# A change to a kernel

A Trainium2 kernel in raw Bass. Each change is traced through the code before it is run; then its result is given, and at the end why.

## The inputs

From the reference program:

~~~python
kernel_name = 'mk_adj_resnorm_d4_adj_r2_2de0ff'
~~~

The reference program's inputs, by name, type and shape:

~~~text
x: float32 [8, 1024, 128]
adj: float32 [1024, 1024]
L0_gnn_W: float32 [128, 128]
L0_gnn_b_lin: float32 [128]
L0_gnn_b: float32 [128]
L1_gnn_W1: float32 [128, 256]
L1_gnn_W2: float32 [256, 512]
L1_gnn_W3: float32 [512, 128]
L2_gnn_W1: float32 [256, 128]
L2_gnn_b1: float32 [256]
L2_gnn_g1: float32 [256]
L2_gnn_be1: float32 [256]
L2_gnn_W2: float32 [128, 256]
L2_gnn_b2: float32 [128]
L2_gnn_g2: float32 [128]
L2_gnn_be2: float32 [128]
L3_gnn_W: float32 [128, 384]
~~~

## The kernel

This version passes the check below. Parts that the changes do not touch are left out, as marked.

~~~python
from contextlib import ExitStack
import concourse.bass as bass
import concourse.mybir as mybir
F32 = mybir.dt.float32
F32R = mybir.dt.float32r
BF16 = mybir.dt.bfloat16
ALU = mybir.AluOpType
ACT = mybir.ActivationFunctionType
AX = mybir.AxisListType
P = 128
NB = 8
N = 1024
NT = N // P
C = 128
BANK = 512
HALVES = N // BANK
BC = NT * C
# ... lines 18 to 20 left out
def as_f32(ap):
    return ap.bitcast(F32)
class Mem:
# ... lines 24 to 27 left out
    def ps(self, name, shape, dt=F32):
        return self.ctx.enter_context(self.nc.psum_tensor(f"{self.tag}_{name}", shape, dt))
# ... lines 30 to 33 left out
def setup(nc, x, adj, keep):
    with ExitStack() as ctx:
# ... lines 36 to 46 left out
        def _(sp):
            for t in range(NT):
                sp.dma_start(a_f[:, t, :], adj[t * P:(t + 1) * P, :]).then_inc(adj_in[t], 16)
# ... lines 50 to 52 left out
            sp.wait_ge(x_in, 16 * NB)
        @block.gpsimd
        def _(pool):
            nc.gpsimd.memset(keep.ident[:], 0.0).then_inc(zeroed, 1)
# ... lines 57 to 60 left out
        def _(dve):
            dve.wait_ge(ident_done, 1)
            nc.vector.tensor_copy(keep.ident_b[:], keep.ident[:]).then_inc(ident_cast, 1)
            for t in range(NT):
                dve.wait_ge(adj_in[t], 16)
                nc.vector.tensor_tensor(a2[:, t, :], a_f[:, t, :], a_f[:, t, :], ALU.mult).then_inc(a2_done, 1)
                nc.vector.tensor_scalar(keep.neg_a[:, t, :], a_f[:, t, :], -1.0, None, ALU.mult).then_inc(a_done, 1)
# ... lines 68 to 79 left out
        def _(act):
            for mt in range(NT):
                act.wait_ge(tr_done, mt + 1)
                nc.scalar.copy(keep.a2t[:, mt, :], pt[:, mt % 4, :]).then_inc(ev_done, 1)
class RowNorm:
# ... lines 85 to 93 left out
    def wait_slot(self, eng, n):
        eng.wait_ge(self.normed, n + 1)
    def wait_done(self, eng, n):
        eng.wait_ge(self.normed, n + 3)
    def vector(self, nc, dve, y, n, slot):
        for t in range(self.width):
            nc.vector.bn_stats(self.stats[:, slot, t, :], y[:, t, :]).then_inc(self.own, 1)
        for t in range(self.width):
            dve.wait_ge(self.own, n * self.width + t + 1)
            dve.sem_inc(self.passed, 1)
            nc.vector.bn_aggr(self.mv[:, slot, t, :], self.stats[:, slot, t, :]).then_inc(self.mv_ready, 1)
# ... lines 105 to 110 left out
    def pool(self, nc, pool, y, out, n, slot):
# ... lines 112 to 114 left out
        nc.gpsimd.tensor_tensor(self.ve[:, slot, :], var, self.consts[:, 0, :], ALU.add).then_inc(self.pool_own, 1)
        nc.gpsimd.tensor_tensor(y, y, mean[:, :, None].broadcast_to(shape), ALU.subtract).then_inc(self.pool_own, 1)
        pool.wait_ge(self.pool_own, 2 + 3 * n + 2)
        nc.gpsimd.tensor_tensor(self.rstd[:, slot, :], self.ve[:, slot, :], self.consts[:, 1, :], ALU.pow).then_inc(self.pool_own, 1)
        pool.wait_ge(self.pool_own, 2 + 3 * n + 3)
        pool.sem_inc(self.pool_passed, 1)
        nc.gpsimd.tensor_tensor(out, y, self.rstd[:, slot, :, None].broadcast_to(shape), ALU.mult).then_inc(self.normed, 1)
def over_graphs(eng, ahead, behind, step):
    def where(b, par):
        def at(d):
            return (b + d, (par + d) % 2) if not isinstance(b, int) or 0 <= b + d < NB else None
# ... lines 126 to 135 left out
def walk(eng, steps, lead, tail, step):
    def where(b, par, first, last):
        def at(k):
            if k < 0:
                return None if first else (b - 1, 1 - par, k + steps)
            if k >= steps:
                return None if last else (b + 1, 1 - par, k - steps)
            return b, par, k
        return at
    def graph(b, par, first=False, last=False):
        for st in range(steps):
            step(where(b, par, first, last), st)
    for st in range(-lead, 0):
        step(where(0, 0, True, False), st)
    graph(0, 0, first=True)
    with eng.Fori(0, NB // 2 - 1) as r:
        graph(2 * r + 1, 1)
        graph(2 * r + 2, 0)
    graph(NB - 1, 1, last=True)
    for st in range(steps, steps + tail):
        step(where(NB - 1, 1, False, True), st)
# ... lines 157 to 165 stand in the diff
        bl = m.sb("bl", [P, 1])
        bo = m.sb("bo", [P, C])
        xc = m.sb("xc", [P, BC])
        xb = m.sb("xb", [P, 2, NT, C])
        xT = m.sb("xT", [P, N])
        hT = m.sb("hT", [P, N])
        hT_hi = [m.sb(f"hT_hi{k}", [P, N], F32R) for k in range(2)]
        hT_lo = [m.sb(f"hT_lo{k}", [P, N], F32R) for k in range(2)]
        h_n = [m.sb(f"h_n{k}", [P, NT, C]) for k in range(2)]
        t_s = m.sb("t_s", [P, 4, N])
        e_s = m.sb("e_s", [P, 4, N])
        rmin = m.sb("rmin", [P, STEPS])
        rsum, rinv = m.sb("rsum", [P, NT]), m.sb("rinv", [P, NT])
        et = [m.sb(f"et{k}", [P, NT, PW]) for k in range(2)]
        oT = m.sb("oT", [P, 2, PW])
        y = m.sb("y", [P, 2, 2, C])
# ... lines 182 to 193 stand in the diff
            eng.wait_ge(s[name], count + CREDIT.get(name, 0))
        def free(eng, name, use):
            eng.wait_ge(s[name], use + 1)
        @block.sync
        def _(sp):
            sp.dma_start(w_f[:], W).then_inc(w_in, 16)
            sp.dma_start(bl[:], b_lin.rearrange("(p o) -> p o", o=1)).then_inc(w_in, 16)
            sp.dma_start(bo[:], b_out.rearrange("(o c) -> o c", o=1).broadcast_to([P, C])).then_inc(w_in, 16)
        @block.tensor
        def _(pe):
            def prepare(b, par, j):
                kind, n = divmod(j, 2)
                if j == 0:
# ... lines 207 to 216 stand in the diff
                        last = nc.tensor.transpose(pX[:, cols], xc[:, (4 * n + t) * P:(4 * n + t + 1) * P], keep.ident[:])
                    elif kind == 2:
                        last = nc.tensor.transpose(pX[:, cols], hT[:, (4 * n + t) * P:(4 * n + t + 1) * P], keep.ident[:])
                if kind == 1:
                    last = nc.tensor.matmul(pX[:], w_f[:], xT[:, n * BANK:(n + 1) * BANK], start=True, stop=True)
                last.then_inc(s["x_ps"], 1)
            def turn(b, par, st):
                pe.wait_ge(s["e_done"], b * STEPS + st + 1)
                for k in range(2):
                    free(pe, f"et_done{k}", b * STEPS + st)
                    for j in range(4):
                        last = nc.tensor.transpose(pE[k][:, j * P:(j + 1) * P], e_s[:, st % 4, (4 * k + j) * P:(4 * k + j + 1) * P],
                                                   keep.ident[:])
# ... lines 230 to 236 stand in the diff
                    for n, (l, r) in enumerate(((hi, hi), (hi, lo), (lo, hi))):
                        last = nc.tensor.matmul(pS[st % 2][:, k, :], l[:, st * P:(st + 1) * P], r[:, k * BANK:(k + 1) * BANK],
                                                start=n == 0, stop=n == 2)
                last.then_inc(s["s_ps"], 1)
            def attend(b, par, ib, tiles):
                if 0 in tiles:
# ... lines 243 to 277 stand in the diff
        def _(act):
# ... lines 279 to 285 stand in the diff
                    nc.scalar.activation(hT[:, part], pX[:], ACT.Identity, bias=bl[:]).then_inc(s["hT_done"], 1)
                    act.wait_ge(s["hT_done"], b * HALVES + n + 1)
                    nc.scalar.copy(hT_hi[par][:, part], hT[:, part]).then_inc(s["hi_done"], 1)
                else:
                    nc.scalar.copy(h_n[par][:, 4 * n:4 * n + 4, :].rearrange("p t c -> p (t c)"), pX[:]).then_inc(s["x_left"], 1)
            def exponential(b, par, st):
                act.wait_ge(s["l_done"], b * STEPS + st + 1)
                nc.scalar.activation(e_s[:, st % 4, :], e_s[:, st % 4, :], ACT.Exp, bias=rmin[:, st:st + 1], scale=-1.0,
                                     accum_out=rsum[:, st:st + 1]).then_inc(s["e_done"], 1)
            def evacuate(b, par, st):
                if st % 2 == 0:
                    free(act, "v_ps", b * PAIRS + st // 2)
                for k in range(2):
                    done(act, f"et_ps{k}", b * STEPS + st + 1)
                    nc.scalar.copy(et[st // 2 % 2][:, 4 * k:4 * k + 4, (st % 2) * P:(st % 2 + 1) * P],
                                   pE[k][:].rearrange("p (j i) -> p j i", i=P)).then_inc(s[f"et_done{k}"], 1)
# ... lines 302 to 319 stand in the diff
        def _(pool):
            for name, n in CREDIT.items():
                for _ in range(n):
                    pool.sem_inc(s[name], 1)
            norm.pool_init(nc, pool)
# ... lines 325 to 331 stand in the diff
                pool.wait_ge(s["x_cur"], b + 1)
                if not first:
                    free(pool, "y_done", (b - 1) * PAIRS)
                nc.gpsimd.tensor_tensor(xb[:, par], xc[:].rearrange("p (t c) -> p t c", c=C),
                                        bo[:, None, :].broadcast_to([P, NT, C]), ALU.add).then_inc(s["xb_done"], 1)
            def step(at, st):
# ... lines 338 to 349 left out
        def _(dve):
            def prepare(b, par, j):
                kind, n = divmod(j, 2)
                if kind == 1:
                    part = slice(n * BANK, (n + 1) * BANK)
                    dve.wait_ge(s["hi_done"], b * HALVES + n + 1)
                    nc.vector.tensor_tensor(hT_lo[par][:, part], hT[:, part], as_f32(hT_hi[par][:, part]), ALU.subtract)\
                        .then_inc(s["x_left"], 1)
            def masked(b, par, st):
                done(dve, "s_ps", b * STEPS + st + 1)
                nc.vector.tensor_tensor(t_s[:, st % 4, :], pS[st % 2][:].rearrange("p a b -> p (a b)"), keep.neg_a[:, st, :],
                                        ALU.mult).then_inc(s["t_done"], 1)
            def no_edge(b, par, st):
                done(dve, "t_done", b * STEPS + st + 1)
                free(dve, "et_ps1", b * STEPS + st)
                nc.vector.tensor_scalar(e_s[:, st % 4, :], t_s[:, st % 4, :], 0.0, -NEG, ALU.is_equal, ALU.mult).then_inc(s["u_done"], 1)
            def row_min(b, par, st):
                dve.wait_ge(s["u_done"], b * STEPS + st + 1)
                dve.sem_inc(s["passed"], 1)
                nc.vector.tensor_tensor_reduce(out=e_s[:, st % 4, :], in0=e_s[:, st % 4, :], in1=t_s[:, st % 4, :],
                                               scale=1.0, scalar=3e38, op0=ALU.add, op1=ALU.min,
                                               accum_out=rmin[:, st:st + 1]).then_inc(s["l_done"], 1)
            def finish(b, par, ib):
                two = slice(2 * ib, 2 * ib + 2)
                nc.vector.reciprocal(rinv[:, two], rsum[:, two]).then_inc(s["rinv_done"], 1)
                dve.wait_ge(s["rinv_done"], b * PAIRS + ib + 1)
                done(dve, "o_ps", b * PAIRS + ib + 1)
                if ib == 0:
                    dve.wait_ge(s["xb_done"], b + 1)
# ... lines 379 to 401 stand in the diff
    def __init__(self, jobs):
        self.jobs = jobs
        self.index = {j: n for n, (j, _) in enumerate(jobs)}
        self.trip = {"p": len(jobs), "a": sum("a" in e for _, e in jobs), "d": sum("d" in e for _, e in jobs)}
    def bank(self, job):
        return self.index[job] % 8
# ... lines 408 to 410 left out
    def before(self, job, back=8):
        n = self.index[job] - back
        return self.jobs[n] if n >= 0 else None
def split_weights(nc, dve, pairs, sem):
    for n, (w, hi, lo) in enumerate(pairs):
        nc.vector.tensor_copy(hi, w).then_inc(sem, 1)
        dve.wait_ge(sem, 2 * n + 1)
        nc.vector.tensor_tensor(lo, w, as_f32(hi), ALU.subtract).then_inc(sem, 1)
def layer1(nc, W1, W2, W3, keep):
# ... lines 420 to 441 left out
    with ExitStack() as ctx:
# ... lines 443 to 447 left out
        n_hi, n_lo = ([m.sb(f"n_{k}{g}", [P, NT * H1], F32R) for g in range(G)] for k in ("hi", "lo"))
        f_hi, f_lo = ([m.sb(f"f_{k}{g}", [P, B1 * N], F32R) for g in range(G)] for k in ("hi", "lo"))
# ... lines 450 to 453 left out
        ps = [m.ps(f"ps{k}", [P, BANK]) for k in range(8)]
# ... lines 455 to 460 left out
        def _(sp):
            sp.dma_start(w1_f[:], W1).then_inc(s["w_in"], 16)
            sp.dma_start(w2_f[:].rearrange("p (k h) -> p k h", h=H2), W2.rearrange("(k p) h -> p k h", p=P)).then_inc(s["w_in"], 16)
            sp.dma_start(w3[:], W3.rearrange("(k p) h -> p k h", p=P)).then_inc(s["w_in"], 16)
        @block.tensor
        def _(pe):
# ... lines 467 to 469 left out
            with pe.Fori(0, NB // G) as r:
# ... lines 471 to 475 left out
                def free(job):
                    before = order.before(job)
                    if before:
                        emptied(before[0])
                    else:
                        emptied(jobs[order.index[job] - 8][0], trips=0)
# ... lines 482 to 552 left out
        def _(act):
            for t in range(NT):
                if t >= 4:
                    act.wait_ge(s["rows"], t - 3)
                nc.scalar.activation(h2t[t % 4 // 2][:, t % 2 * 2:t % 2 * 2 + 2, :].rearrange("p q n -> p (q n)"), keep.neg_a[:, t, :],
                                     ACT.Copy, accum_out=keep.rows[:, t:t + 1]).then_inc(s["rows"], 1)
# ... lines 559 to 592 left out
        def _(dve):
            dve.wait_ge(s["w_in"], 48)
            split_weights(nc, dve, ((w1_f[:], w1_hi[:], w1_lo[:]), (w2_f[:], w2_hi[:], w2_lo[:])), s["w_split"])
            def split_x(b, g):
                x_g, part = keep.x_all[:, bass.ds(b * BC, BC)], slice(BC, 2 * BC)
# ... lines 598 to 600 left out
            def trip(r, last):
# ... lines 602 to 608 left out
                for job, by in order.jobs:
# ... lines 610 to 615 left out
                    part = slice(n * BANK, (n + 1) * BANK)
# ... lines 617 to 641 left out
def layer2_graph(nc, W1, b1, g1, be1, W2, b2, g2, be2, keep, l2):
    with ExitStack() as ctx:
# ... lines 644 to 707 left out
        def _(dve):
# ... lines 709 to 713 left out
            for mt in range(NT):
# ... lines 715 to 720 left out
                nc.vector.tensor_tensor_reduce(out=scratch[:, mt % 2, :], in0=as_f32(keep.a2t[:, mt, mt * P:(mt + 1) * P]), in1=keep.ident[:],
                                               scale=1.0, scalar=0.0, op0=ALU.mult, op1=ALU.add,
# ... lines 723 to 732 left out
def layer2_hidden(nc, keep, l2):
    KH = 2
    with ExitStack() as ctx:
# ... lines 736 to 746 left out
        def half(n):
# ... lines 748 to 756 left out
        def _(pe):
# ... lines 758 to 773 left out
            def step(at):
# ... lines 775 to 781 left out
        def _(act):
# ... lines 783 to 792 left out
            def step(at):
# ... lines 794 to 799 left out
        def _(dve):
            def split_x(b, par):
# ... lines 802 to 807 left out
                nc.vector.tensor_tensor(x_lo[par][:], xs_g, as_f32(x_hi[par][:]), ALU.subtract).then_inc(s["x_lo"], 1)
            def low(b, par):
                for n in range(HALVES):
                    dve.wait_ge(s["agg_ps"], b * HALVES + n + 1)
                    nc.vector.tensor_tensor(agg[par][:, half(n)], pA[par][n][:], l2.dinv_all[:, half(n)], ALU.mult).then_inc(s["agg_done"], 1)
# ... lines 813 to 815 left out
            def statistics(b, par):
                for j, (n, k) in enumerate(JOBS):
                    dve.wait_ge(s["hid_out"], (b + 1) * HJ + j + 1)
                    nc.vector.bn_stats(l2.stats[:, k, bass.ds((b * HALVES + n) * 6, 6)],
                                       l2.hT[:, k, bass.ds(b * N + n * BANK, BANK)]).then_inc(s["stats"], 1)
            def step(at):
# ... lines 822 to 828 left out
def batch_norm_terms(nc, dve, stats, g, be, t, sems, k, done):
# ... lines 830 to 834 left out
    nc.vector.tensor_tensor(t["scale"][:, k:k + 1], t["rstd"][:, k:k + 1], g, ALU.mult).then_inc(own, 1)
    dve.wait_ge(own, 3 * k + 2)
    nc.vector.tensor_tensor(t["mean_s"][:, k:k + 1], t["mv"][:, k, 0:1], t["scale"][:, k:k + 1], ALU.mult).then_inc(own, 1)
    dve.wait_ge(own, 3 * k + 3)
    nc.vector.tensor_tensor(t["shift"][:, k:k + 1], be, t["mean_s"][:, k:k + 1], ALU.subtract).then_inc(done, 1)
# ... lines 840 to 843 left out
def layer2_output(nc, keep, l2):
    KH, H = 2, 2 * P
    with ExitStack() as ctx:
# ... lines 847 to 855 left out
        ps = [m.ps(f"ps{k}", [P, HALVES, BANK]) for k in range(2)]
# ... lines 857 to 859 left out
        oT = l2.hT[:, 0, :]
# ... lines 861 to 879 left out
        def _(pe):
            def product(at):
# ... lines 882 to 888 left out
                last.then_inc(s["o_ps"], 1)
# ... lines 890 to 898 left out
        def _(act):
            def rectify(b, par):
                if not isinstance(b, int) or b >= 2:
                    act.wait_ge(s["o_ps"], b - 1)
                for k in range(KH):
                    nc.scalar.activation(r_f[:, par, k, :], l2.hT[:, k, bass.ds(b * N, N)], ACT.Relu,
                                         bias=t1["shift"][:, k:k + 1], scale=t1["scale"][:, k:k + 1]).then_inc(s["r_done"], 1)
            def first(at):
                if ahead := at(1):
                    rectify(*ahead)
                if now := at(0):
                    b, par = now
                    act.wait_ge(s["o_ps"], b + 1)
# ... lines 912 to 914 left out
            def second(at):
                b, par = at(0)
                if not isinstance(b, int) or b >= 2:
                    act.wait_ge(s["y_done"], b - 1)
                nc.scalar.activation(z[:, par, :], oT[:, bass.ds(b * N, N)], ACT.Identity, bias=t2["shift"][:],
                                     scale=t2["scale"][:]).then_inc(s["z_done"], 1)
# ... lines 921 to 925 left out
        def _(dve):
# ... lines 927 to 929 left out
            def split(b, par):
                for k in range(KH):
# ... lines 932 to 934 left out
                    nc.vector.tensor_tensor(r_lo[:, par, k], r_f[:, par, k], as_f32(r_hi[:, par, k]), ALU.subtract).then_inc(s["r_lo"], 1)
            def first(at):
                if ahead := at(1):
                    split(*ahead)
                if now := at(0):
                    b, par = now
                    dve.wait_ge(s["o_done"], b + 1)
                    for n in range(HALVES):
                        nc.vector.bn_stats(stats2[:, bass.ds((b * HALVES + n) * 6, 6)],
                                           oT[:, bass.ds(b * N + n * BANK, BANK)]).then_inc(s["stats"], 1)
            def second(at):
# ... lines 946 to 948 left out
                nc.vector.tensor_tensor(y[:, par].rearrange("p t c -> p (t c)"), flat(pz[par]), keep.x_all[:, bass.ds(b * BC, BC)], ALU.add)\
                    .then_inc(s["y_done"], 1)
                dve.wait_ge(s["y_done"], b + 1)
                norm.vector(nc, dve, y[:, par], b, par)
            over_graphs(dve, 1, 0, first)
            dve.wait_ge(s["stats"], NB * HALVES)
# ... lines 955 to 969 left out
        layer2_hidden(nc, keep, l2)
        layer2_output(nc, keep, l2)
def layer3(nc, W, keep, out):
    NH, HD = 4, 32
    PAIRS = NT // 2
    STEPS = NT * NH
# ... lines 976 to 982 stand in the diff
    ATTEND = {0: [0], 1: [1], 2: [2], 3: [3], 4: [4], 5: [5], 6: [6, 7]}
    LOADS = 16 * 4 * NH
    with ExitStack() as ctx:
        m = Mem(nc, ctx, "l3")
        w = m.sb("w", [P, 3 * C])
        xT = m.sb("xT", [P, N])
        hi_s, lo_s = m.sb("hi_s", [P, N], F32R), m.sb("lo_s", [P, N], F32R)
        k4 = [m.sb(f"k4_{k}", [P, NH, N], F32R) for k in range(2)]
        q4 = m.sb("q4", [P, NH, N], F32R)
        v_n = [m.sb(f"v_n{k}", [P, NT, C]) for k in range(2)]
        e_s = m.sb("e_s", [P, 4, N])
        rmin = m.sb("rmin", [P, STEPS])
        rsum, rinv = m.sb("rsum", [P, PAIRS, 2, NH]), m.sb("rinv", [P, 2, 2, NH])
        et = [m.sb(f"et{k}", [P, NH, NT, PW]) for k in range(2)]
        oT = m.sb("oT", [P, 2, PW])
        y = m.sb("y", [P, 2, 2, C])
        norm = RowNorm(m, 2)
# ... lines 1000 to 1016 stand in the diff
            sp.dma_start(w[:, 2 * C:3 * C], W[:, 2 * C:3 * C]).then_inc(s["out_done1"], 16)
# ... lines 1018 to 1055 stand in the diff
        def _(pool):
            for name, n in CREDIT.items():
# ... lines 1058 to 1088 stand in the diff
                        last = nc.tensor.matmul(pX[:, t * P:(t + 1) * P], xT[:, at:at + P], w[:, 2 * C:3 * C], start=True, stop=True)
                else:
                    at = C if kind == K else 0
                    last = nc.tensor.matmul(pX[:], w[:, at:at + C], xT[:, n * BANK:(n + 1) * BANK], start=True, stop=True)
                last.then_inc(s["x_ps"], 1)
            def turn(b, par, st):
                pe.wait_ge(s["e_done"], b * STEPS + st + 1)
# ... lines 1096 to 1101 left out
            def scores(b, par, st):
                ib, h, i2 = st // 8, st % 8 // 2, st % 2
                at = (2 * ib + i2) * P
                free(pe, "l_done", b * STEPS + st)
                if st == 0:
                    pe.wait_ge(s["k_in"], LOADS * (b + 1))
                if st in (0, STEPS // 2):
                    pe.wait_ge(s[f"q_in{2 * st // STEPS}"], LOADS * (b + 1))
# ... lines 1110 to 1113 left out
            def attend(b, par, ib, tiles):
# ... lines 1115 to 1123 left out
                                                et[ib % 2][:, h, j, :], start=j == 0, stop=j == NT - 1)
                if NT - 1 in tiles:
                    last.then_inc(s["v_ps"], 1)
            def turn_out(b, par, ib):
                done(pe, "oT_done", b * PAIRS + ib + 1)
                if not (isinstance(b, int) and b == 0 and ib == 0):
                    pe.wait_ge(s["turned_left"], b * PAIRS + ib)
# ... lines 1131 to 1149 stand in the diff
                prepare(0, 0, kind, n)
            walk(pe, STEPS, 3, 9, step)
        @block.scalar
# ... lines 1153 to 1170 stand in the diff
                                     accum_out=rsum[:, st // 8, st % 2, st % 8 // 2:st % 8 // 2 + 1]).then_inc(s["e_done"], 1)
            def evacuate(b, par, st):
                ib, h, i2 = st // 8, st % 8 // 2, st % 2
                if st % 8 == 0:
                    free(act, "v_ps", b * PAIRS + ib)
                done(act, "et_ps0", b * STEPS + st + 1)
                nc.scalar.copy(et[ib % 2][:, h, 0:4, i2 * P:(i2 + 1) * P], pE[0][:].rearrange("p (j i) -> p j i", i=P))\
                    .then_inc(s["et_done0"], 1)
                if st in BOTH:
                    done(act, "et_ps1", b * STEPS + st + 1)
                    nc.scalar.copy(et[ib % 2][:, h, 4:8, i2 * P:(i2 + 1) * P], pE[1][:].rearrange("p (j i) -> p j i", i=P))\
                        .then_inc(s["et_done1"], 1)
            def copy_sum(b, par, ib):
                done(act, "v_ps", b * PAIRS + ib + 1)
                free(act, "o_ps", b * PAIRS + ib)
                nc.scalar.copy(oT[:, ib % 2, :], pV[:]).then_inc(s["oT_done"], 1)
            def step(at, st):
                if ahead := at(st + 1):
                    exponential(*ahead)
                if now := at(st):
                    evacuate(*now)
                if (behind := at(st - 8)) and behind[2] % 8 == 7:
                    copy_sum(behind[0], behind[1], behind[2] // 8)
                if st in PREP and (later := at(st + STEPS)):
                    prepare(later[0], later[1], *PREP[st])
            for kind, n in ORDER:
                prepare(0, 0, kind, n)
            walk(act, STEPS, 1, 8, step)
        @block.vector
        def _(dve):
# ... lines 1201 to 1209 stand in the diff
                free(dve, "et_ps1", b * STEPS + st)
                dve.sem_inc(s["passed"], 1)
                nc.vector.tensor_tensor_reduce(out=e_s[:, st % 4, :], in0=pS[st % 2][:].rearrange("p a b -> p (a b)"),
                                               in1=keep.neg_a[:, 2 * ib + i2, :], scale=1.0, scalar=3e38, op0=ALU.add, op1=ALU.min,
                                               accum_out=rmin[:, st:st + 1]).then_inc(s["l_done"], 1)
            def evacuate(b, par, st):
                ib, h, i2 = st // 8, st % 8 // 2, st % 2
# ... lines 1217 to 1219 left out
                nc.vector.tensor_copy(et[ib % 2][:, h, 4:8, i2 * P:(i2 + 1) * P], pE[1][:].rearrange("p (j i) -> p j i", i=P))\
                    .then_inc(s["et_done1"], 1)
            def finish(b, par, v):
                n, slot = b * PAIRS + v, v % 2
                two = slice(2 * v, 2 * v + 2)
                nc.vector.reciprocal(rinv[:, slot], rsum[:, v]).then_inc(s["rinv0"], 1)
                dve.wait_ge(s["rinv0"], n + 1)
                nc.vector.tensor_tensor(rinv[:, slot], rinv[:, slot], keep.has_edge[:, two, None].broadcast_to([P, 2, NH]), ALU.mult)\
                    .then_inc(s["rinv1"], 1)
                dve.wait_ge(s["rinv1"], n + 1)
                done(dve, "o_ps", n + 1)
                norm.wait_slot(dve, n)
# ... lines 1232 to 1243 stand in the diff
                if ahead := at(st + 2):
                    row_min(*ahead)
                if st not in BOTH and (now := at(st)):
# ... lines 1247 to 1257 stand in the diff
        m = Mem(nc, ctx, "keep")
        keep = Keep()
        keep.x_all = m.sb("x_all", [P, NB * BC])
        keep.neg_a = m.sb("neg_a", [P, NT, N], BF16)
        keep.ident = m.sb("ident", [P, P])
        keep.ident_b = m.sb("ident_b", [P, P], BF16)
        keep.rows = m.sb("rows", [P, NT])
        keep.has_edge = m.sb("has_edge", [P, NT])
# ... lines 1266 to 1287 left out
~~~

## The check

Each version is built for the chip and then run in the instruction-level simulator with its race detector on. The run must end, and the outputs must be finite and agree with the reference within bounds. A version can fail by a data race, a semaphore race, a deadlock, NaN or inf, wrong values, a read of memory that it has not written, or a refusal by the build. The simulator fills memory that was never written with NaN and refuses most reads of bytes that still belong to an earlier tile.

## Change 1, to the kernel above

~~~diff
--- before.py
+++ after.py
@@ -157,9 +157,9 @@
 def layer0(nc, W, b_lin, b_out, keep):
     PAIRS = NT // 2
     PW = 2 * P
-    PREP = 6
     STEPS = NT
-    FIRST = 1
+    PREP = range(1, 7)
+    NP = len(PREP)
     with ExitStack() as ctx:
         m = Mem(nc, ctx, "l0")
         w_f = m.sb("w_f", [P, C])
@@ -182,12 +182,12 @@
         norm = RowNorm(m, 2)
         pS = [m.ps(f"pS{k}", [P, HALVES, BANK]) for k in range(2)]
         pE = [m.ps(f"pE{k}", [P, BANK]) for k in range(2)]
-        pV = m.ps("pV", [P, PW])
+        pV = m.ps("pV", [P, 2, PW])
         pX = m.ps("pX", [P, BANK])
         s = {n: m.sem(n) for n in (
             "w_in", "passed", "x_cur", "xb_done", "x_ps", "x_left", "hT_done", "hi_done", "s_ps", "t_done", "u_done", "l_done",
             "e_done", "et_ps0", "et_ps1", "et_done0", "et_done1", "v_ps", "oT_done", "o_ps", "rinv_done", "y_done")}
-        CREDIT = {"t_done": 2, "et_ps1": 4, "et_done0": 1, "et_done1": 1, "v_ps": 2, "oT_done": 1, "o_ps": 2, "y_done": 1, "x_left": 1}
+        CREDIT = {"t_done": 2, "et_ps1": 4, "et_done0": 1, "et_done1": 1, "v_ps": 2, "o_ps": 2, "y_done": 1, "x_left": 1}
         w_in = s["w_in"]
         block = ctx.enter_context(nc.Block())
         def done(eng, name, count):
@@ -207,10 +207,7 @@
                     pe.wait_ge(s["x_cur"], b + 1)
                 if kind == 2:
                     pe.wait_ge(s["hT_done"], b * HALVES + n + 1)
-                free(pe, "x_left", b * PREP + j)
-                turned = (b - 1) * PAIRS + (j + FIRST) // 2 - 1
-                if not isinstance(turned, int) or turned > 0:
-                    done(pe, "y_done", turned)
+                free(pe, "x_left", b * NP + j)
                 for t in range(4):
                     cols = slice(t * P, (t + 1) * P)
                     if kind == 0:
@@ -230,7 +227,7 @@
                     last.then_inc(s[f"et_ps{k}"], 1)
             def scores(b, par, st):
                 if st == 0:
-                    done(pe, "x_left", b * PREP + 4)
+                    done(pe, "x_left", b * NP + 4)
                 free(pe, "t_done", b * STEPS + st)
                 hi, lo = hT_hi[par], hT_lo[par]
                 for k in range(HALVES):
@@ -243,35 +240,30 @@
                     done(pe, "et_done0", b * STEPS + 2 * ib + 2)
                     done(pe, "et_done1", b * STEPS + 2 * ib + 2)
                     if ib == 0:
-                        done(pe, "x_left", b * PREP + PREP)
-                    free(pe, "oT_done", b * PAIRS + ib)
+                        done(pe, "x_left", b * NP + NP)
+                    free(pe, "y_done", b * PAIRS + ib)
                 for j in tiles:
-                    last = nc.tensor.matmul(pV[:], h_n[par][:, j, :], et[ib % 2][:, j, :], start=j == 0, stop=j == NT - 1)
+                    last = nc.tensor.matmul(pV[:, 0, :], h_n[par][:, j, :], et[ib % 2][:, j, :], start=j == 0, stop=j == NT - 1)
                 if NT - 1 in tiles:
                     last.then_inc(s["v_ps"], 1)
             def turn_out(b, par, ib):
-                done(pe, "oT_done", b * PAIRS + ib + 1)
-                free(pe, "y_done", b * PAIRS + ib)
-                ahead = max(2 * ib + 4 - FIRST, 0) if 2 * ib + 4 < STEPS else PREP + max(2 * ib + 4 - STEPS - FIRST, 0)
-                if isinstance(b, int):
-                    ahead = min(ahead, (NB - 1 - b) * PREP)
-                done(pe, "x_left", (b + 1) * PREP + ahead)
+                pe.wait_ge(s["oT_done"], b * PAIRS + ib + 1)
                 for i2 in range(2):
-                    last = nc.tensor.transpose(pX[:, i2 * P:(i2 + 1) * P], oT[:, ib % 2, i2 * P:(i2 + 1) * P], keep.ident[:])
+                    last = nc.tensor.transpose(pV[:, 1, i2 * P:(i2 + 1) * P], oT[:, ib % 2, i2 * P:(i2 + 1) * P], keep.ident[:])
                 last.then_inc(s["o_ps"], 1)
             def step(at, st):
                 if now := at(st):
                     turn(*now)
                 if (behind := at(st - 3)) and behind[2] % 2 == 1:
                     turn_out(behind[0], behind[1], behind[2] // 2)
+                if st in PREP and (later := at(st + STEPS)):
+                    prepare(later[0], later[1], PREP.index(st))
                 if ahead := at(st + 3):
                     scores(*ahead)
                 if behind := at(st - 2):
                     attend(behind[0], behind[1], behind[2] // 2, (range(0, 4), range(4, 8))[behind[2] % 2])
-                if FIRST <= st < FIRST + PREP and (later := at(st + STEPS)):
-                    prepare(later[0], later[1], st - FIRST)
             pe.wait_ge(w_in, 48)
-            for j in range(PREP):
+            for j in range(NP):
                 prepare(0, 0, j)
             walk(pe, STEPS, 3, 3, step)
         @block.scalar
@@ -279,7 +271,7 @@
             def prepare(b, par, j):
                 kind, n = divmod(j, 2)
                 part = slice(n * BANK, (n + 1) * BANK)
-                act.wait_ge(s["x_ps"], b * PREP + j + 1)
+                act.wait_ge(s["x_ps"], b * NP + j + 1)
                 if kind == 0:
                     nc.scalar.copy(xT[:, part], pX[:]).then_inc(s["x_left"], 1)
                 elif kind == 1:
@@ -302,18 +294,18 @@
             def copy_sum(b, par, ib):
                 done(act, "v_ps", b * PAIRS + ib + 1)
                 free(act, "o_ps", b * PAIRS + ib)
-                nc.scalar.copy(oT[:, ib % 2, :], pV[:]).then_inc(s["oT_done"], 1)
+                nc.scalar.copy(oT[:, ib % 2, :], pV[:, 0, :]).then_inc(s["oT_done"], 1)
             def step(at, st):
                 if ahead := at(st + 1):
                     exponential(*ahead)
                 if now := at(st):
                     evacuate(*now)
+                if st in PREP and (later := at(st + STEPS)):
+                    prepare(later[0], later[1], PREP.index(st))
                 if (behind := at(st - 2)) and behind[2] % 2 == 1:
                     copy_sum(behind[0], behind[1], behind[2] // 2)
-                if FIRST <= st < FIRST + PREP and (later := at(st + STEPS)):
-                    prepare(later[0], later[1], st - FIRST)
             act.wait_ge(w_in, 48)
-            for j in range(PREP):
+            for j in range(NP):
                 prepare(0, 0, j)
             walk(act, STEPS, 1, 2, step)
         @block.gpsimd
@@ -325,7 +317,7 @@
             pool.wait_ge(w_in, 48)
             def take_x(b, par, first):
                 if not first:
-                    pool.wait_ge(s["x_ps"], (b - 1) * PREP + 2)
+                    pool.wait_ge(s["x_ps"], (b - 1) * NP + 2)
                     pool.wait_ge(s["xb_done"], b)
                 nc.gpsimd.tensor_copy(xc[:], keep.x_all[:, bass.ds(b * BC, BC)]).then_inc(s["x_cur"], 1)
             def add_bias(b, par, first):
@@ -379,23 +371,23 @@
                 norm.wait_slot(dve, b * PAIRS + ib)
                 for i2 in range(2):
                     t = 2 * ib + i2
-                    last = nc.vector.scalar_tensor_tensor(out=y[:, ib % 2, i2, :], in0=pX[:, i2 * P:(i2 + 1) * P],
+                    last = nc.vector.scalar_tensor_tensor(out=y[:, ib % 2, i2, :], in0=pV[:, 1, i2 * P:(i2 + 1) * P],
                                                           scalar=rinv[:, t:t + 1], in1=xb[:, par, t, :], op0=ALU.mult, op1=ALU.add)
                 last.then_inc(s["y_done"], 1)
                 done(dve, "y_done", b * PAIRS + ib + 1)
                 norm.vector(nc, dve, y[:, ib % 2], b * PAIRS + ib, ib % 2)
             def step(at, st):
+                if (behind := at(st - 3)) and behind[2] % 2 == 1:
+                    finish(behind[0], behind[1], behind[2] // 2)
                 if ahead := at(st + 3):
                     masked(*ahead)
-                if (behind := at(st - 3)) and behind[2] % 2 == 1:
-                    finish(behind[0], behind[1], behind[2] // 2)
+                if st in PREP and (later := at(st + STEPS)):
+                    prepare(later[0], later[1], PREP.index(st))
                 if ahead := at(st + 2):
                     row_min(*ahead)
                 if ahead := at(st + 3):
                     no_edge(*ahead)
-                if FIRST <= st < FIRST + PREP and (later := at(st + STEPS)):
-                    prepare(later[0], later[1], st - FIRST)
-            for j in range(PREP):
+            for j in range(NP):
                 prepare(0, 0, j)
             walk(dve, STEPS, 3, 3, step)
 class Order:
@@ -976,7 +968,7 @@
     PW = 2 * P
     SCALE = float(HD) ** -0.5
     X, K, V, Q = range(4)
-    PREP = {9: (X, 0), 10: (X, 1), 11: (K, 0), 12: (K, 1), 17: (V, 0), 18: (V, 1), 19: (Q, 0), 20: (Q, 1)}
+    PREP = {9: (X, 0), 10: (X, 1), 11: (K, 0), 12: (K, 1), 18: (Q, 0), 19: (Q, 1), 21: (V, 0), 22: (V, 1)}
     ORDER = list(PREP.values())
     NP = len(ORDER)
     BOTH = range(1, STEPS, 4)
@@ -1000,17 +992,34 @@
         pS = [m.ps(f"pS{k}", [P, HALVES, BANK]) for k in range(2)]
         pE = [m.ps(f"pE{k}", [P, BANK]) for k in range(2)]
         pV = m.ps("pV", [P, PW])
-        pX = m.ps("pX", [P, BANK])
+        p_prep = m.ps("p_prep", [P, BANK])
+        START = [p_prep[:], pS[0][:, 0, :], pS[0][:, 1, :], pS[1][:, 0, :], pS[1][:, 1, :], pE[0][:], pE[1][:], p_prep[:]]
         s = {n: m.sem(n) for n in (
             "passed", "sp_passed", "x_cur", "x_ps", "x_left", "hi_done", "k_in", "q_in0", "q_in1",
             "s_ps", "l_done", "e_done", "et_ps0", "et_ps1", "et_done0", "et_done1", "v_ps", "oT_done", "o_ps",
             "rinv0", "rinv1", "scaled", "turned_left", "y_done", "out_done0", "out_done1")}
-        CREDIT = {"l_done": 2, "et_ps1": 4, "et_done0": 1, "et_done1": 1, "v_ps": 2, "oT_done": 1, "o_ps": 2, "x_left": 1}
+        CREDIT = {"l_done": 2, "et_ps1": 4, "et_done0": 1, "et_done1": 1, "v_ps": 2, "x_cur": 1, "oT_done": 1, "o_ps": 2, "x_left": 1}
         block = ctx.enter_context(nc.Block())
         def done(eng, name, count):
             eng.wait_ge(s[name], count + CREDIT.get(name, 0))
         def free(eng, name, use):
             eng.wait_ge(s[name], use + 1)
+        def load_k(eng, par, g, src):
+            for h in range(NH):
+                eng.dma_start(as_f32(k4[par][g * HD:(g + 1) * HD, h, :]), as_f32(src[h * HD:(h + 1) * HD, :])).then_inc(s["k_in"], 16)
+        def load_q(eng, g, half):
+            part = slice(half * BANK, (half + 1) * BANK)
+            for h in range(NH):
+                eng.dma_start(as_f32(q4[g * HD:(g + 1) * HD, h, part]), as_f32((hi_s, lo_s)[g // 2][h * HD:(h + 1) * HD, part]))\
+                    .then_inc(s[f"q_in{half}"], 16)
+        first_k = k4[1][:, 0, :], k4[1][:, 1, :]
+        def load_first(eng, groups):
+            done(eng, "x_left", ORDER.index((K, 1)) + 1)
+            for g in groups:
+                load_k(eng, 0, g, first_k[g % 2])
+            done(eng, "x_left", ORDER.index((Q, 1)) + 1)
+            for g in groups:
+                load_q(eng, g, 0)
         @block.sync
         def _(sp):
             sp.dma_start(w[:, 0:2 * C], W[:, 0:2 * C]).then_inc(s["out_done0"], 16)
@@ -1018,38 +1027,31 @@
             def stack_k(b, par):
                 done(sp, "x_left", b * NP + ORDER.index((K, 1)) + 1)
                 for g in range(4):
-                    for h in range(NH):
-                        sp.dma_start(as_f32(k4[par][g * HD:(g + 1) * HD, h, :]),
-                                     as_f32((hi_s, lo_s)[g % 2][h * HD:(h + 1) * HD, :])).then_inc(s["k_in"], 16)
-            def stack_q(b, half):
-                part = slice(half * BANK, (half + 1) * BANK)
-                for g in range(4):
-                    for h in range(NH):
-                        sp.dma_start(as_f32(q4[g * HD:(g + 1) * HD, h, part]),
-                                     as_f32((hi_s, lo_s)[g // 2][h * HD:(h + 1) * HD, part])).then_inc(s[f"q_in{half}"], 16)
+                    load_k(sp, par, g, (hi_s, lo_s)[g % 2])
             def store(b, v):
                 norm.wait_done(sp, b * PAIRS + v)
                 sp.sem_inc(s["sp_passed"], 1)
                 sp.dma_start(out[bass.ds(b, 1), v * PW:(v + 1) * PW, :].rearrange("o (t p) c -> p (o t) c", p=P), y[:, v % 2])\
                     .then_inc(s[f"out_done{v % 2}"], 16)
             def step(at, st):
-                if (behind := at(st - 12)) and behind[2] % 8 == 7:
+                if (behind := at(st - 15)) and behind[2] % 8 == 7:
                     store(behind[0], behind[2] // 8)
                 if st == 13 and (later := at(st + STEPS)):
                     stack_k(later[0], later[1])
-                if st == 21 and (later := at(st + STEPS)):
-                    done(sp, "x_left", later[0] * NP + NP)
+                if st == 20 and (later := at(st + STEPS)):
+                    done(sp, "x_left", later[0] * NP + ORDER.index((Q, 1)) + 1)
                     sp.sem_inc(s["sp_passed"], 1)
                     done(sp, "s_ps", (later[0] - 1) * STEPS + STEPS // 2)
-                    stack_q(later[0], 0)
+                    for g in range(4):
+                        load_q(sp, g, 0)
                 if st == STEPS - 1 and (later := at(st + STEPS)):
                     done(sp, "s_ps", later[0] * STEPS)
-                    stack_q(later[0], 1)
-            stack_k(0, 0)
-            done(sp, "x_left", NP)
-            stack_q(0, 0)
-            stack_q(0, 1)
-            walk(sp, STEPS, 0, 12, step)
+                    for g in range(4):
+                        load_q(sp, g, 1)
+            load_first(sp, (0, 1))
+            for g in range(4):
+                load_q(sp, g, 1)
+            walk(sp, STEPS, 0, 15, step)
             for k in range(2):
                 sp.wait_ge(s[f"out_done{k}"], 16 * (NB * PAIRS // 2 + 1))
         @block.gpsimd
@@ -1058,31 +1060,36 @@
                 for _ in range(n):
                     pool.sem_inc(s[name], 1)
             norm.pool_init(nc, pool)
-            def take_x(b, par, first):
-                if not first:
+            def take_x(b, par):
+                if not isinstance(b, int) or b > 1:
                     pool.wait_ge(s["v_ps"], (b - 1) * PAIRS + CREDIT["v_ps"])
                 nc.gpsimd.tensor_copy(v_n[par][:].rearrange("p t c -> p (t c)"), keep.x_all[:, bass.ds(b * BC, BC)]).then_inc(s["x_cur"], 1)
             def step(at, st):
                 if st == 8 and (later := at(STEPS)):
-                    take_x(later[0], later[1], False)
-                if (behind := at(st - 11)) and behind[2] % 8 == 7:
+                    take_x(later[0], later[1])
+                if (behind := at(st - 14)) and behind[2] % 8 == 7:
                     n, v = behind[0] * PAIRS + behind[2] // 8, behind[2] // 8
                     norm.pool(nc, pool, y[:, v % 2], y[:, v % 2], n, v % 2)
-            take_x(0, 0, True)
-            walk(pool, STEPS, 0, 11, step)
+            load_first(pool, (2, 3))
+            walk(pool, STEPS, 0, 14, step)
         @block.tensor
         def _(pe):
             def prepare(b, par, kind, n):
                 j = ORDER.index((kind, n))
-                if j == 0:
-                    pe.wait_ge(s["x_cur"], b + 1)
-                free(pe, "x_left", b * NP + j)
+                start = isinstance(b, int) and b == 0
+                pX, x_t = (START[j], keep.x_all[:, 0:BC].rearrange("p (t c) -> p t c", c=C)) if start else (p_prep, v_n[par])
+                if start and kind != X:
+                    done(pe, "x_left", n + 1)
+                elif not start:
+                    if j == 0:
+                        pe.wait_ge(s["x_cur"], b + 1)
+                    free(pe, "x_left", b * NP + j)
                 turned = (b - 1) * PAIRS + list(PREP)[j] // 8 - 1
                 if not isinstance(turned, int) or turned > 0:
                     pe.wait_ge(s["turned_left"], turned)
                 if kind == X:
                     for t in range(4):
-                        last = nc.tensor.transpose(pX[:, t * P:(t + 1) * P], v_n[par][:, 4 * n + t, :], keep.ident[:])
+                        last = nc.tensor.transpose(pX[:, t * P:(t + 1) * P], x_t[:, 4 * n + t, :], keep.ident[:])
                 elif kind == V:
                     for t in range(4):
                         at = (4 * n + t) * P
@@ -1131,19 +1138,19 @@
                 last_graph = isinstance(b, int) and b == NB - 1
                 done(pe, "x_left", (b + 1) * NP + (0 if last_graph else sum(st < 8 * ib + 16 for st in PREP)))
                 for i2 in range(2):
-                    last = nc.tensor.transpose(pX[:, i2 * P:(i2 + 1) * P], oT[:, ib % 2, i2 * P:(i2 + 1) * P], keep.ident[:])
+                    last = nc.tensor.transpose(p_prep[:, i2 * P:(i2 + 1) * P], oT[:, ib % 2, i2 * P:(i2 + 1) * P], keep.ident[:])
                 last.then_inc(s["o_ps"], 1)
             def step(at, st):
                 if now := at(st):
                     turn(*now)
+                if st in PREP and (later := at(st + STEPS)):
+                    prepare(later[0], later[1], *PREP[st])
                 if ahead := at(st + 3):
                     scores(*ahead)
                 if (behind := at(st - 9)) and behind[2] % 8 == 7:
                     turn_out(behind[0], behind[1], behind[2] // 8)
                 if (behind := at(st - 8)) and behind[2] % 8 in ATTEND:
                     attend(behind[0], behind[1], behind[2] // 8, ATTEND[behind[2] % 8])
-                if st in PREP and (later := at(st + STEPS)):
-                    prepare(later[0], later[1], *PREP[st])
             pe.wait_ge(s["out_done0"], 16)
             pe.wait_ge(s["out_done1"], 16)
             for kind, n in ORDER:
@@ -1153,18 +1160,22 @@
         def _(act):
             def prepare(b, par, kind, n):
                 part = slice(n * BANK, (n + 1) * BANK)
-                if (kind, n) == (K, 0):
-                    if not (isinstance(b, int) and b == 0):
-                        act.wait_ge(s["q_in1"], LOADS * b)
-                if (kind, n) == (Q, 0):
+                start = isinstance(b, int) and b == 0
+                pX = START[ORDER.index((kind, n))] if start else p_prep
+                if (kind, n) == (K, 0) and not start:
+                    act.wait_ge(s["q_in1"], LOADS * b)
+                if (kind, n) == (Q, 0) and not start:
                     act.wait_ge(s["k_in"], LOADS * (b + 1))
+                if (kind, n) == (V, 0) and start:
+                    done(act, "x_left", ORDER.index((V, 0)))
                 act.wait_ge(s["x_ps"], b * NP + ORDER.index((kind, n)) + 1)
+                hi = first_k[0] if start and kind == K else hi_s
                 if kind == X:
                     nc.scalar.copy(xT[:, part], pX[:]).then_inc(s["x_left"], 1)
                 elif kind == V:
                     nc.scalar.copy(v_n[par][:, 4 * n:4 * n + 4, :].rearrange("p t c -> p (t c)"), pX[:]).then_inc(s["x_left"], 1)
                 else:
-                    nc.scalar.activation(hi_s[:, part], pX[:], ACT.Copy, scale=-SCALE if kind == Q else 1.0).then_inc(s["hi_done"], 1)
+                    nc.scalar.activation(hi[:, part], pX[:], ACT.Copy, scale=-SCALE if kind == Q else 1.0).then_inc(s["hi_done"], 1)
             def exponential(b, par, st):
                 act.wait_ge(s["l_done"], b * STEPS + st + 1 + CREDIT["l_done"])
                 nc.scalar.activation(e_s[:, st % 4, :], e_s[:, st % 4, :], ACT.Exp, bias=rmin[:, st:st + 1], scale=-1.0,
@@ -1201,9 +1212,12 @@
             def prepare(b, par, kind, n):
                 if kind in (K, Q):
                     part = slice(n * BANK, (n + 1) * BANK)
+                    start = isinstance(b, int) and b == 0
+                    pX = START[ORDER.index((kind, n))] if start else p_prep
+                    hi, lo = first_k if start and kind == K else (hi_s, lo_s)
                     dve.wait_ge(s["hi_done"], b * 4 + 2 * (kind == Q) + n + 1)
-                    nc.vector.scalar_tensor_tensor(out=lo_s[:, part], in0=pX[:], scalar=-SCALE if kind == Q else 1.0,
-                                                   in1=as_f32(hi_s[:, part]), op0=ALU.mult, op1=ALU.subtract).then_inc(s["x_left"], 1)
+                    nc.vector.scalar_tensor_tensor(out=lo[:, part], in0=pX[:], scalar=-SCALE if kind == Q else 1.0,
+                                                   in1=as_f32(hi[:, part]), op0=ALU.mult, op1=ALU.subtract).then_inc(s["x_left"], 1)
             def row_min(b, par, st):
                 ib, i2 = st // 8, st % 2
                 done(dve, "s_ps", b * STEPS + st + 1)
@@ -1232,12 +1246,14 @@
                 dve.wait_ge(s[f"out_done{slot}"], 16 * (b * (PAIRS // 2) + v // 2 + 1))
                 for i2 in range(2):
                     nc.vector.tensor_tensor(y[:, slot, i2, :].rearrange("p (h d) -> p h d", d=HD),
-                                            pX[:, i2 * P:(i2 + 1) * P].rearrange("p (h d) -> p h d", d=HD),
+                                            p_prep[:, i2 * P:(i2 + 1) * P].rearrange("p (h d) -> p h d", d=HD),
                                             rinv[:, slot, i2, :, None].broadcast_to([P, NH, HD]), ALU.mult)\
                         .then_inc(s["turned_left" if i2 else "scaled"], 1)
                 dve.wait_ge(s["turned_left"], n + 1)
                 y_two = y[:, slot].rearrange("p t c -> p (t c)")
                 nc.vector.tensor_tensor(y_two, y_two, keep.x_all[:, bass.ds(b * BC + v * PW, PW)], ALU.add).then_inc(s["y_done"], 1)
+            def statistics(b, par, v):
+                n, slot = b * PAIRS + v, v % 2
                 dve.wait_ge(s["y_done"], n + 1)
                 norm.vector(nc, dve, y[:, slot], n, slot)
             def step(at, st):
@@ -1247,11 +1263,13 @@
                     evacuate(*now)
                 if (behind := at(st - 10)) and behind[2] % 8 == 7:
                     finish(behind[0], behind[1], behind[2] // 8)
+                if (behind := at(st - 14)) and behind[2] % 8 == 7:
+                    statistics(behind[0], behind[1], behind[2] // 8)
                 if st in PREP and (later := at(st + STEPS)):
                     prepare(later[0], later[1], *PREP[st])
             for kind, n in ORDER:
                 prepare(0, 0, kind, n)
-            walk(dve, STEPS, 2, 10, step)
+            walk(dve, STEPS, 2, 14, step)
 def graph_layers(nc, x, adj, L0_W, L0_b_lin, L0_b, L1_W1, L1_W2, L1_W3, L2_W1, L2_b1, L2_g1, L2_be1, L2_W2, L2_b2, L2_g2, L2_be2,
                  L3_W, out):
     with ExitStack() as ctx:
~~~

### Trace

**Step 1, the hunks.**
- layer0 constants: `PREP = range(1, 7)`, `NP` = 6.
- layer0 PSUM: `pV` becomes [P, 2, PW], with `pX` kept for preparation. `oT_done` loses its credit.
- layer0 PE: `prepare` drops its `turned` wait and moves ahead of `scores`. `attend` writes `pV[:, 0, :]` and waits on `y_done`. `turn_out` writes `pV[:, 1, :]`.
- layer0 ACT, Pool, DVE: `NP` renaming, `prepare` moved earlier, `finish` moved to the front of the DVE step.
- layer3 constants: Q now comes before V in `PREP`. `START` spreads the first graph over `p_prep`, `pS` and `pE`. `x_cur` gets a credit.
- layer3 SP and Pool: `load_k`, `load_q`, `load_first`. Pool issues half of the first loads, and `take_x(0)` is gone.
- layer3 PE, ACT, DVE: start branches. `statistics` is split from `finish`, and tails become 14 and 15.

**Step 2, layer0 PSUM.** `pV` holds 2 × 256 × 4 = 2048 bytes, one bank. With `pS` 4, `pE` 2 and `pX` 1, the total is eight banks.

Does a transpose into half 1 disturb an open group in half 0? The Trainium skill's PSUM page says a first matmul clears the bits of the whole bank. `attend(ib)` runs at steps 2ib+2 and 2ib+3, and `turn_out(ib)` at 2ib+4, before that step's `attend(ib+1)`. No group is open then.

Collisions: `turn_out` waits `oT_done` ≥ 4b+ib+1, so ACT has finished reading half 0. `attend` of the next pair waits `y_done` ≥ 4b+ib+2 including credit 1, so DVE has read half 1. The users of the bank are serialized.

**Step 3, layer0 moved work.** Does `reciprocal(rinv…, rsum…)` still follow ACT's `rsum`? `finish(ib)` at step 2ib+4 now precedes that step's `masked`. The previous step's `masked(2ib+6)` waited for `s_ps` from PE step 2ib+3, after `turn(2ib+3)` waited `e_done`. That covers row 2ib+1. In the last graph `masked` stops at step 4. `finish(2)` is then covered by `finish(1)`'s `o_ps`, which follows `turn(6)`; `finish(3)` is covered by `finish(2)`'s `o_ps`, which follows `turn(7)`. Ordered.

Is there a cycle? PE step 2ib+2 runs `turn_out(ib-1)`, which needs `copy_sum(ib-1)` at ACT step 2ib+1. ACT's `prepare` before it needs only PE's `prepare` of step 2ib+1. `attend(ib)` needs `finish(ib-1)`, first in DVE step 2ib+2. No cycle appears. Pool's `step` body is left out, so nothing is claimed about it.

**Step 4, layer3 steady state.** `turn_out(ib)` runs at 8ib+16. Its `PREP` counts are 4, 8, 8, 8, matching jobs before steps 16, 24, 32 and 40. `prepare` at step 18 waits `turned_left` for pair 0, finished at DVE step 17. Q1 at step 19 precedes SP's step 20, whose `x_left` count is 6. `statistics` at 8v+21, Pool at 8v+21 and the store at 8v+22 all precede `finish(v+2)` at 8v+33. The last tail steps are 45, 45 and 46, matching tails 14, 14 and 15.

For b = 1, `x_cur` ≥ 2 is credit 1 plus `take_x(1)`. From b = 2 on, `take_x` waits for the V groups of graph b-2. These counts agree.

**Step 5, START banks.** Jobs 0 to 7 are X0, X1, K0, K1, Q0, Q1, V0, V1. Does `scores(0)` overwrite an unread bank? It waits for `k_in` ≥ 256 and `q_in0` ≥ 256. The Q loads are issued after six evacuations, so `pS` and `pE[0]` are free. `pE[1]` (V0) is read by ACT before `exponential(0)`, whose `e_done` gates `turn(0)`. V1 reuses `p_prep` after X0's copy. No bank clash is found.

**Step 6, temporaries.** `first_k` lies in `k4[1]`. ACT writes row 0 and DVE row 1, and the DMAs read them after four evacuations. `stack_k(1)` overwrites them only after PE has waited `k_in` and graph 1's K is evacuated. `k_in` and `q_in0` each receive 8 loads from SP and 8 from Pool, 256 in all, and the wait needs every one.

**Step 7, the credit of `x_left`.** Pool adds 1 to `x_left` at the start. Previously PE's first `prepare` waited `x_cur`, incremented by Pool after the credits, and then `free(pe, "x_left", …)`. Now the start branch for X has neither wait; it runs after `out_done0` and `out_done1`, which SP's DMAs raise. What orders Pool's credit before ACT's X0 and X1 increments?

No printed line does. `load_first` on Pool comes later and is waited for only at `scores(0)`. K0 executes `done(pe, "x_left", 1)`, a wait for 2. It can be met by credit + X0, or by X0 + X1 with Pool late. K1's wait for 3 can be met by credit + X0 + X1, or by X0 + X1 + K0's DVE increment. SP's wait for 5 has the same second way: X0, X1, K0, K1, Q0.

**Step 8, does data suffer?** X0 and X1 come in ACT order, K0 to Q1 in DVE order after ACT's `hi_done`, and V0 waits for six with `done(act, "x_left", ORDER.index((V, 0)))`. Without the credit, each wait is met only later than intended, so `xT` and `first_k` are always written. Values stay right. The flaw is in the semaphore alone: an increment from Pool that is unordered with PE's wait, and a threshold that different increments can reach.

**Step 9, other layer3 credits.** `l_done`, `et_done0`, `et_ps1` and `o_ps` are first used at or after `scores(0)`, whose `k_in` wait depends on Pool's DMAs after its credits. ACT and DVE follow PE. Only `x_left` is exposed.

**Step 10, weighing.** Memory, banks, counts and step order close. The one fault found is `x_left` in layer3's first graph: the removed `x_cur` and `free` waits took away the order between Pool's credit and ACT's increments. It exists in the dependency graph on every schedule, though in time the credit would normally land first and the numbers would be unharmed. A detector judging by order should report a semaphore race; one judging only the values reached would let the version pass.

Verdict before the run: it fails with a semaphore race (chance of passing: 45 in 100).

### Result

The version failed with a semaphore race.

~~~text
SemaphoreRace: Activation (I-9435) increments semaphore 223:l3_x_left from 2 to 3 and is not ordered after PE (I-6616)'s wait for it >= 2, which can be met by Pool (I-6331) (incremented it to 1) and also by this update: on hardware the wait may pass after either.
~~~

## Trying a fix

Step 7 found it: in `l3_x_left`, Pool's I-6331 (to 1) is the credit, PE's I-6616 (`>= 2`) is K0's wait, and Activation's I-9435 (2 to 3) is X1's copy. PE must see the credit before X0 is issued.

~~~diff
--- before.py
+++ after.py
@@ -1154,4 +1154,5 @@
             pe.wait_ge(s["out_done0"], 16)
             pe.wait_ge(s["out_done1"], 16)
+            free(pe, "x_left", 0)
             for kind, n in ORDER:
                 prepare(0, 0, kind, n)
~~~

The new wait for 1 precedes X0's transposes, so X0's increment comes after it and only Pool's credit can meet it first. K0's 2 is then credit plus X0, and X1 follows both. `x_left` is the last entry of `CREDIT`, so the other credits are ordered too. Pool's credits wait for nothing, so no deadlock arises, and no count changes. The remaining risk is a later fault in layer3 that this stop hid. Chance of passing: 82 in 100.

The patched version stopped with an error in the simulator.

~~~text
RuntimeError: Attempt to update semaphore #225 l3_k_in in software dma but it must start at 0 and instead its value is 16
~~~

### A second try, on top of the first

The `x_left` race is gone; the run now meets a fault that it hid. `l3_k_in`, number 225, must be 0 when a software DMA first updates it, and it is 16. `load_first` issues groups 0 and 1 from SP, a hardware queue, and groups 2 and 3 from Pool, the software queue, all on `k_in`; the 16 is likely SP's first load. The added `load_first(pool, (2, 3))` set it off. `load_q` repeats the slip on `q_in0`. Pool needs a semaphore of its own: its 8 K and 8 Q loads raise `first_in` by 16 × 16 = 256, `LOADS`. The totals of `k_in` and `q_in0` then fall by 8 × 16 = 128, so PE's and ACT's waits fall by `LOADS // 2`. Moving the loads to SP would undo the split.

~~~diff
--- before.py
+++ after.py
@@ -996,5 +996,5 @@
         START = [p_prep[:], pS[0][:, 0, :], pS[0][:, 1, :], pS[1][:, 0, :], pS[1][:, 1, :], pE[0][:], pE[1][:], p_prep[:]]
         s = {n: m.sem(n) for n in (
-            "passed", "sp_passed", "x_cur", "x_ps", "x_left", "hi_done", "k_in", "q_in0", "q_in1",
+            "passed", "sp_passed", "x_cur", "x_ps", "x_left", "hi_done", "k_in", "q_in0", "q_in1", "first_in",
             "s_ps", "l_done", "e_done", "et_ps0", "et_ps1", "et_done0", "et_done1", "v_ps", "oT_done", "o_ps",
             "rinv0", "rinv1", "scaled", "turned_left", "y_done", "out_done0", "out_done1")}
@@ -1005,20 +1005,20 @@
         def free(eng, name, use):
             eng.wait_ge(s[name], use + 1)
-        def load_k(eng, par, g, src):
+        def load_k(eng, par, g, src, sem="k_in"):
             for h in range(NH):
-                eng.dma_start(as_f32(k4[par][g * HD:(g + 1) * HD, h, :]), as_f32(src[h * HD:(h + 1) * HD, :])).then_inc(s["k_in"], 16)
-        def load_q(eng, g, half):
+                eng.dma_start(as_f32(k4[par][g * HD:(g + 1) * HD, h, :]), as_f32(src[h * HD:(h + 1) * HD, :])).then_inc(s[sem], 16)
+        def load_q(eng, g, half, sem=None):
             part = slice(half * BANK, (half + 1) * BANK)
             for h in range(NH):
                 eng.dma_start(as_f32(q4[g * HD:(g + 1) * HD, h, part]), as_f32((hi_s, lo_s)[g // 2][h * HD:(h + 1) * HD, part]))\
-                    .then_inc(s[f"q_in{half}"], 16)
+                    .then_inc(s[sem or f"q_in{half}"], 16)
         first_k = k4[1][:, 0, :], k4[1][:, 1, :]
-        def load_first(eng, groups):
+        def load_first(eng, groups, k_sem="k_in", q_sem="q_in0"):
             done(eng, "x_left", ORDER.index((K, 1)) + 1)
             for g in groups:
-                load_k(eng, 0, g, first_k[g % 2])
+                load_k(eng, 0, g, first_k[g % 2], k_sem)
             done(eng, "x_left", ORDER.index((Q, 1)) + 1)
             for g in groups:
-                load_q(eng, g, 0)
+                load_q(eng, g, 0, q_sem)
         @block.sync
         def _(sp):
@@ -1071,5 +1071,5 @@
                     n, v = behind[0] * PAIRS + behind[2] // 8, behind[2] // 8
                     norm.pool(nc, pool, y[:, v % 2], y[:, v % 2], n, v % 2)
-            load_first(pool, (2, 3))
+            load_first(pool, (2, 3), "first_in", "first_in")
             walk(pool, STEPS, 0, 14, step)
         @block.tensor
@@ -1112,7 +1112,10 @@
                 free(pe, "l_done", b * STEPS + st)
                 if st == 0:
-                    pe.wait_ge(s["k_in"], LOADS * (b + 1))
-                if st in (0, STEPS // 2):
-                    pe.wait_ge(s[f"q_in{2 * st // STEPS}"], LOADS * (b + 1))
+                    if isinstance(b, int) and b == 0:
+                        pe.wait_ge(s["first_in"], LOADS)
+                    pe.wait_ge(s["k_in"], LOADS * (b + 1) - LOADS // 2)
+                    pe.wait_ge(s["q_in0"], LOADS * (b + 1) - LOADS // 2)
+                if st == STEPS // 2:
+                    pe.wait_ge(s["q_in1"], LOADS * (b + 1))
                 for k in range(HALVES):
                     last = nc.tensor.matmul(pS[st % 2][:, k, :], q4[:, h, at:at + P], k4[par][:, h, k * BANK:(k + 1) * BANK],
@@ -1167,5 +1170,5 @@
                     act.wait_ge(s["q_in1"], LOADS * b)
                 if (kind, n) == (Q, 0) and not start:
-                    act.wait_ge(s["k_in"], LOADS * (b + 1))
+                    act.wait_ge(s["k_in"], LOADS * (b + 1) - LOADS // 2)
                 if (kind, n) == (V, 0) and start:
                     done(act, "x_left", ORDER.index((V, 0)))
~~~

Only Pool raises `first_in`, from 0 to 256, and only SP raises `k_in` and `q_in0`. PE's first scores wait for all three, so every load still lands before `k4` and `q4` are read, and the temporaries are overwritten later than that. `q_in1` stays at 256 a graph. One more semaphore is used. The risks are a wait on these counts in a left-out line, and a fault deeper in layer3. Chance of passing: 77 in 100.

The patched version passed the check.

The run confirms the two patches together; neither was passed alone, and the patched version was not run on a chip. They cure both faults. Pool's sixteen updates of `first_in` show that only its first must find 0. The split loads stay; given up are one semaphore and any start of X0 before Pool's credits. "PE must see the credit before X0 is issued" is stricter than the rule: a wait for 1 on ACT before X0's copy would also put X0's and X1's increments after the credit (not run). "Wait for all three, so every load" is too wide: PE's `q_in1` wait covers half 1.

## Why change 1 failed

For a wait for at least a count, an increment that the wait did not count is safe if it is ordered after the wait, or after every increment that the wait counted. The detector's message applies this rule. X1's increment follows X0's on ACT, but nothing put it after Pool's credit or after PE's wait. Before the change, `x_cur` and then `free(pe, "x_left", …)` at the first `prepare` gave that order.

By the code, a late credit only delays each threshold: 2 then means that X0 and X1 are both copied. A chip would read the right data as far as `x_left` goes, so there only the checker objects (not run on a chip).

The second rule comes from the simulator's error and from the Trainium skill's DMA page, which asks for a dedicated semaphore that is 0 at its first DMA use. Before the change SP alone issued the loads on `k_in` and `q_in0`, so no software DMA met a count that a hardware queue had raised.

The trace in hindsight. The forecast was right. Step 7 decided it, with the unordered credit and the two ways to meet K0's wait. Step 8's view that the data would survive agrees with the code; no run shows it. The result settles step 10's doubt: the detector judges by order. Step 10's "one fault" was one too few: step 6 counted the SP and Pool loads on `k_in` and `q_in0` correctly but did not ask whether the two may share a semaphore. In step 9, PE's `l_done` wait comes before its `k_in` wait, though the increments of `l_done` by DVE come after both. Step 3 left Pool's unprinted layer0 `step` body open; the patched version leaves layer0 as it is and passes the check.

To carry over. When a first trip is special-cased and skips the usual waits, check each wait on a semaphore that another engine credits: an increment that the wait does not count is safe if it is ordered after the wait, or after the credit and the other increments that the wait counts. Ordering the credit before the first real increment is one way to get this. When DMAs that raise one semaphore are split between a hardware queue and Pool's software queue, the semaphore must be 0 at the software queue's first update; a semaphore of its own, with the waits recounted, ensures that.
